# A change to a kernel

A Trainium2 kernel in Tile. Each change is traced through the code before it is run; then its result is given, and at the end why.

## The inputs

From the reference program:

~~~python
kernel_name = 'mk_adj_preln_d1_adj_512_0e1a82'
def setup_inputs(seed: int = 0):
    np.random.seed(seed)
    _w = jnp.asarray
    def _rec_inputs():
        import jax
        import jax.numpy as jnp
        _gk = jax.random.key(seed)
        x = -1.394e-06 + 0.9999 * jax.random.normal(jax.random.fold_in(_gk, 1), (32, 512, 512), jnp.float32)
        _a = jax.random.bernoulli(jax.random.fold_in(_gk, 2), 0.0078125, (32, 512, 512))
        _a = jnp.logical_or(_a, jnp.swapaxes(_a, -1, -2))
        _a = jnp.logical_or(_a, jnp.eye(512, dtype=bool))
        adj = _a.astype(jnp.int32)
        return x, adj
    x, adj = _rec_inputs()
    def _L0_gnn_setup():
        import jax, jax.numpy as jnp
        import numpy as np
        NEG_INF = -1000000000.0
        NEG_SLOPE = 0.2
        def gat_layer(x, mask, W, a_src, a_dst, bias, concat):
            B, N, _ = x.shape
            H, F = a_src.shape
            xl = (x @ W).reshape(B, N, H, F)
            asrc = jnp.einsum('bnhf,hf->bnh', xl, a_src)
            adst = jnp.einsum('bnhf,hf->bnh', xl, a_dst)
            e = jax.nn.leaky_relu(asrc[:, :, None, :] + adst[:, None, :, :], NEG_SLOPE)
            e = jnp.where(mask[..., None], e, NEG_INF)
            attn = jax.nn.softmax(e, axis=1)
            out = jnp.einsum('bsdh,bshf->bdhf', attn, xl)
            if concat:
                out = out.reshape(B, N, H * F)
            else:
                out = out.mean(axis=2)
            return out + bias
        key = jax.random.key(seed)
        ks = jax.random.split(key, 10)
        B, N, Din, Fh, H, Dout = (8, 1024, 512, 256, 4, 512)
        s = 0.05
        return {'adj': jax.random.randint(ks[0], (B, N, N), 0, 2, dtype=jnp.int32), 'x': jax.random.normal(ks[1], (B, N, Din), dtype=jnp.float32), 'W1': jax.random.normal(ks[2], (Din, H * Fh), dtype=jnp.float32) * s, 'att_src1': jax.random.normal(ks[3], (H, Fh), dtype=jnp.float32) * s, 'att_dst1': jax.random.normal(ks[4], (H, Fh), dtype=jnp.float32) * s, 'b1': jax.random.normal(ks[5], (H * Fh,), dtype=jnp.float32) * s, 'W2': jax.random.normal(ks[6], (H * Fh, Dout), dtype=jnp.float32) * s, 'att_src2': jax.random.normal(ks[7], (1, Dout), dtype=jnp.float32) * s, 'att_dst2': jax.random.normal(ks[8], (1, Dout), dtype=jnp.float32) * s, 'b2': jax.random.normal(ks[9], (Dout,), dtype=jnp.float32) * s}
    _L0_gnn_all = _L0_gnn_setup()
    _L0_gnn_in = {k: v for k, v in _L0_gnn_all.items() if k in ('W1', 'att_src1', 'att_dst1', 'b1', 'W2', 'att_src2', 'att_dst2', 'b2', )}
    del _L0_gnn_all
    return {
        "x": x,
        "adj": adj,
        "L0_gnn_W1": _L0_gnn_in["W1"],
        "L0_gnn_att_src1": _L0_gnn_in["att_src1"],
        "L0_gnn_att_dst1": _L0_gnn_in["att_dst1"],
        "L0_gnn_b1": _L0_gnn_in["b1"],
        "L0_gnn_W2": _L0_gnn_in["W2"],
        "L0_gnn_att_src2": _L0_gnn_in["att_src2"],
        "L0_gnn_att_dst2": _L0_gnn_in["att_dst2"],
        "L0_gnn_b2": _L0_gnn_in["b2"],
    }
~~~

## The kernel

This version passes the check below.

~~~python
from contextlib import ExitStack
import concourse.bass as bass
import concourse.tile as tile
from concourse import mybir
from concourse._compat import with_exitstack
from concourse.masks import make_identity
F32 = mybir.dt.float32
BF16 = mybir.dt.bfloat16
I32 = mybir.dt.int32
AF = mybir.ActivationFunctionType
OP = mybir.AluOpType
PSUM = bass.MemoryType.PSUM
DRAM = bass.MemoryType.DRAM
P = 128
EPS = 1e-5
SLOPE = 0.2
BIG = 2.0**100
def rows_of(ap, n):
    return bass.AP(tensor=ap.tensor, offset=ap.offset, ap=[[0, n], [1, ap.shape[-1]]])
@with_exitstack
def tile_gat(
    ctx: ExitStack,
    tc: tile.TileContext,
    x: bass.AP,
    adj: bass.AP,
    w1: bass.AP,
    as1: bass.AP,
    ad1: bass.AP,
    b1: bass.AP,
    w2: bass.AP,
    as2: bass.AP,
    ad2: bass.AP,
    b2: bass.AP,
    out: bass.AP,
):
    nc = tc.nc
    B, N, D = x.shape
    H, FH = as1.shape
    HF = H * FH
    DO = w2.shape[1]
    NT = N // P
    KT = D // P
    FT = HF // P
    FPH = FH // P
    W = FH + 2
    assert N == 512 and D == 512 and DO == D and FH == 256 and H == 4
    const = ctx.enter_context(tc.tile_pool(name="const", bufs=1))
    work = ctx.enter_context(tc.tile_pool(name="work", bufs=2))
    psum = ctx.enter_context(tc.tile_pool(name="psum", bufs=1, space=PSUM))
    dram = ctx.enter_context(tc.tile_pool(name="dram", bufs=2, space=DRAM))
    nc.scalar.preload_act_table_set("natural_log_exp_and_others")
    identf = const.tile([P, P], F32, name="identf")
    make_identity(nc, identf)
    identb = const.tile([P, P], BF16, name="identb")
    nc.vector.tensor_copy(identb, identf)
    diag = const.tile([P, P], BF16, name="diag")
    nc.vector.tensor_scalar_mul(diag, identf, BIG)
    half = const.tile([P, NT], F32, name="half")
    nc.vector.memset(half, -0.5)
    w1_sb = const.tile([P, KT, H, W], F32, name="w1_sb")
    KH = FT // 2
    W2H = DO // 2 + 1
    w2_sb = const.tile([P, 7, KH, W2H], F32, name="w2_sb")
    b1_sb = const.tile([P, FT], F32, name="b1_sb")
    b2_sb = const.tile([P, DO], F32, name="b2_sb")
    xl = const.tile([P, NT, H, W], F32, name="xl")
    xl2 = const.tile([P, NT, DO + 2], F32, name="xl2")
    def weights1():
        for k in range(KT):
            nc.sync.dma_start(
                w1_sb[:, k, :, 2:], w1[k * P : (k + 1) * P, :].rearrange("p (h f) -> p h f", h=H)
            )
        for h in range(H):
            for a, v in enumerate((as1, ad1)):
                bc = work.tile([P, FH], F32, tag="l", name=f"a1_{a}_{h}", bufs=3)
                nc.sync.dma_start(bc, rows_of(v[h], P))
                for k in range(KT):
                    junk = work.tile([P, FH], F32, tag="et", name=f"j1_{a}_{h}_{k}", bufs=2)
                    nc.vector.scalar_tensor_tensor(
                        junk, w1_sb[:, k, h, 2:], 1.0, bc, op0=OP.mult, op1=OP.mult,
                        accum_out=w1_sb[:, k, h, a : a + 1],
                    )
    def weights2():
        b11, b21, b22, b12 = (w2_sb[:, i] for i in (0, 1, 2, 6))
        at = {(0, 0): b11, (0, 1): b12, (1, 0): b21, (1, 1): b22}
        for (r, c), t in at.items():
            nc.sync.dma_start(
                t[:, :, 1 - c : W2H - c],
                w2[r * HF // 2 : (r + 1) * HF // 2, c * DO // 2 : (c + 1) * DO // 2].rearrange(
                    "(k p) f -> p k f", p=P
                ),
            )
        nc.sync.dma_start(b1_sb, b1.rearrange("(c p) -> p c", p=P))
        nc.sync.dma_start(b2_sb, rows_of(b2, P))
        part = const.tile([P, 2, FT, 2], F32, name="part")
        for a, v in enumerate((as2, ad2)):
            bc = work.tile([P, DO], F32, tag="l", name=f"a2_{a}", bufs=3)
            nc.sync.dma_start(bc, rows_of(v[0], P))
            for (r, c), t in at.items():
                for k in range(KH):
                    junk = work.tile([P, DO], F32, tag="et", name=f"j2_{a}_{r}_{c}_{k}", bufs=2)
                    nc.vector.scalar_tensor_tensor(
                        junk[:, : DO // 2], t[:, k, 1 - c : W2H - c], 1.0,
                        bc[:, c * DO // 2 : (c + 1) * DO // 2], op0=OP.mult, op1=OP.mult,
                        accum_out=part[:, a, r * KH + k, c : c + 1],
                    )
        for a in range(2):
            for r in range(2):
                g = part[:, a, r * KH : (r + 1) * KH, :]
                col = slice(0, 1) if a == 0 else slice(W2H - 1, W2H)
                nc.vector.tensor_add(at[r, a][:, :, col], g[:, :, 0:1], g[:, :, 1:2])
        t4, t1, t2, t3 = (w2_sb[:, i] for i in (3, 4, 5, 6))
        nc.vector.tensor_sub(t1, b12, b11)
        nc.vector.tensor_sub(t2, b22, t1)
        nc.vector.tensor_sub(t3, b22, b12)
        nc.vector.tensor_sub(t4, b21, t2)
    XT, ADJ, HT, MASK, MASKT = {}, {}, {}, {}, {}
    def load(b):
        XT[b] = []
        for t in range(NT):
            xt = work.tile([P, D], F32, tag="x", name=f"x{b}_{t}", bufs=4)
            nc.sync.dma_start(xt, x[b, t * P : (t + 1) * P, :])
            XT[b].append(xt)
    def load_adj(b):
        ADJ[b] = []
        for t in range(NT):
            a = work.tile([P, N], I32, tag="adj", name=f"adj{b}_{t}", bufs=2)
            nc.sync.dma_start(a, adj[b, t * P : (t + 1) * P, :])
            ADJ[b].append(a)
    def norm(b):
        stats = work.tile([P, NT, nc.vector.BN_STATS_DIM], F32, tag="stats", name=f"stats{b}")
        mv = work.tile([P, NT, nc.vector.BN_AGGR_DIM], F32, tag="mv", name=f"mv{b}")
        for t in range(NT):
            nc.vector.bn_stats(stats[:, t, :], XT[b][t])
            nc.vector.bn_aggr(mv[:, t, :], stats[:, t, :])
        rstd = work.tile([P, NT], F32, tag="rstd", name=f"rstd{b}")
        nc.vector.tensor_scalar_add(rstd, mv[:, :, 1], EPS)
        nc.gpsimd.tensor_tensor(rstd, rstd, half, op=OP.pow)
        yield
        HT[b] = work.tile([P, KT, N], F32, tag="ht", name=f"ht{b}", bufs=1)
        for t in range(NT):
            hn = XT[b][t]
            nc.vector.tensor_scalar(
                hn, hn, mv[:, t, 0:1], rstd[:, t : t + 1], op0=OP.subtract, op1=OP.mult
            )
            ps = psum.tile([P, KT, P], F32, tag="tp", name=f"pht{b}_{t}", bufs=2)
            for k in range(KT):
                nc.tensor.transpose(ps[:, k, :], hn[:, k * P : (k + 1) * P], identf)
            nc.scalar.activation(HT[b][:, :, t * P : (t + 1) * P], ps, AF.Relu)
            yield
        del XT[b]
    def masks(b):
        m = work.tile([P, NT, N], BF16, tag="m", name=f"m{b}", bufs=3)
        for t, a in enumerate(ADJ.pop(b)):
            nc.vector.tensor_scalar(m[:, t, :], a, 0.0, BIG, op0=OP.is_gt, op1=OP.mult)
        blocks = bass.AP(tensor=m.tensor, offset=m.offset, ap=[m.ap[0], [N + P, NT], [1, P]])
        nc.vector.tensor_max(blocks, blocks, diag[:, None, :].to_broadcast([P, NT, P]))
        MASK[b] = m
    def turned_masks(b):
        m = MASK[b]
        MASKT[b] = work.tile([P, NT, N], BF16, tag="mt", name=f"mt{b}", bufs=2)
        for d in range(NT):
            ps = psum.tile([P, N], BF16, tag="tp", name=f"pm{b}_{d}", bufs=2)
            for t in range(NT):
                nc.tensor.transpose(
                    ps[:, t * P : (t + 1) * P], m[:, t, d * P : (d + 1) * P], identb
                )
            nc.vector.tensor_scalar_add(MASKT[b][:, d, :], ps, -BIG)
            yield
    class Soft:
        def __init__(self, b, layer, cols, give):
            self.b, self.layer, self.cols_of, self.give = b, layer, cols, give
            self.g = 2 if layer == 1 else 1
            self.sc, self.lo, self.asr, self.r, self.rr, self.p = {}, {}, {}, {}, {}, {}
        def spread(self, v, rows, tag, more):
            name = f"{self.b}_{self.layer}_{more}"
            k = rows * NT
            ps = psum.tile([k, P], F32, tag="tp", name=f"p{tag}{name}", bufs=2)
            nc.tensor.transpose(ps, v, identf)
            sb = work.tile([k, P], F32, tag=f"r{tag}{k}", name=f"r{tag}{name}")
            nc.vector.tensor_copy(sb, ps)
            dr = dram.tile([k, P], F32, tag=f"d{tag}{k}", name=f"d{tag}{name}")
            nc.sync.dma_start(dr, sb)
            o = work.tile([P, 2, N], F32, tag=f"o{tag}", name=f"o{tag}{name}", bufs=2)
            nc.sync.dma_start(
                o[:, :rows].rearrange("p r n -> p (r n)"),
                bass.AP(tensor=dr.tensor, offset=dr.offset, ap=[[0, P], [1, rows * N]]),
            )
            return o
        def columns(self, i):
            n, lay = self.g, self.layer
            sc = work.tile([P, 2, n, NT], F32, tag=f"sc{lay}", name=f"sc{self.b}_{lay}_{i}", bufs=3)
            self.cols_of(sc, i)
            lo = work.tile([P, 2, n, NT], F32, tag=f"lo{lay}", name=f"lo{self.b}_{lay}_{i}", bufs=3)
            nc.vector.tensor_scalar_mul(lo[:, 0], sc[:, 0], 1.0 - SLOPE)
            nc.vector.tensor_scalar_mul(lo[:, 1], sc[:, 0], SLOPE)
            self.sc[i], self.lo[i] = sc, lo
        def rows(self, i):
            self.asr[i] = self.spread(
                self.sc[i][:, 0].rearrange("p h t -> p (h t)"), self.g, "as", i
            )
        def first(self, h):
            i, j = divmod(h, self.g)
            name = f"{self.b}_{self.layer}_{h}"
            ad = self.sc[i][:, 1, j, :]
            low = work.tile([P, NT], F32, tag="low", name=f"low{name}")
            tot = work.tile([P, NT], F32, tag="tot", name=f"tot{name}")
            for d in range(NT):
                e = work.tile([P, N], F32, tag="l", name=f"l{name}_{d}", bufs=3)
                nc.vector.tensor_scalar(e, self.asr[i][:, j, :], ad[:, d : d + 1], None, op0=OP.add)
                nc.vector.scalar_tensor_tensor(e, e, SLOPE, e, op0=OP.mult, op1=OP.max)
                nc.vector.tensor_tensor_reduce(
                    out=e, in0=e, in1=MASKT[self.b][:, d, :], scale=-1.0, scalar=BIG,
                    op0=OP.add, op1=OP.min, accum_out=low[:, d : d + 1],
                )
                nc.scalar.activation(
                    e, e, AF.Exp, bias=low[:, d : d + 1], scale=-1.0, accum_out=tot[:, d : d + 1]
                )
            nc.scalar.activation(tot, tot, AF.Ln)
            nc.vector.tensor_sub(low, low, tot)
            r = work.tile([P, 2, NT], F32, tag="r", name=f"r{name}")
            nc.vector.tensor_add(r[:, 0, :], ad, low)
            nc.vector.scalar_tensor_tensor(
                r[:, 1, :], ad, SLOPE, low, op0=OP.mult, op1=OP.add
            )
            self.r[h] = r
        def turn(self, h):
            self.rr[h] = self.spread(self.r.pop(h).rearrange("p i t -> p (i t)"), 2, "rr", h)
        def second(self, h):
            i, j = divmod(h, self.g)
            p = work.tile([P, NT, N], F32, tag="p", name=f"p{self.b}_{self.layer}_{h}", bufs=3)
            rr = self.rr.pop(h)
            lo = self.lo[i]
            for t in range(0, NT, 2):
                for u in (t, t + 1):
                    nc.vector.scalar_tensor_tensor(
                        p[:, u, :], rr[:, 0, :], lo[:, 0, j, u : u + 1], rr[:, 1, :],
                        op0=OP.add, op1=OP.max,
                    )
                    nc.scalar.activation(
                        p[:, u, :], p[:, u, :], AF.Exp, bias=lo[:, 1, j, u : u + 1]
                    )
                pp = p[:, t : t + 2, :]
                nc.vector.tensor_tensor(pp, pp, MASK[self.b][:, t : t + 2, :], op=OP.min)
            self.give(h, p)
    PS1, PS2, H1, LEFT = {}, {}, {}, {}
    def project1(b):
        ht = HT.pop(b)
        for hp in (0, 2):
            for t in range(NT):
                for h in (hp, hp + 1):
                    ps = psum.tile([P, 512], F32, tag="mm", name=f"pxl{b}_{t}_{h}", bufs=6)
                    for k in range(KT):
                        nc.tensor.matmul(
                            ps[:, :W], ht[:, k, t * P : (t + 1) * P], w1_sb[:, k, h, :],
                            start=(k == 0), stop=(k == KT - 1),
                        )
                    nc.scalar.activation(xl[:, t, h, :], ps[:, :W], AF.Copy)
                yield
    def cols1(sc, i):
        nc.vector.tensor_copy(
            sc, xl[:, :, 2 * i : 2 * i + 2, 0:2].rearrange("p t h c -> p c h t")
        )
    def gather1(b):
        H1[b] = work.tile([P, FT, N], F32, tag="h1", name=f"h1{b}", bufs=1)
        for h in range(H):
            p = PS1.pop((b, h))
            for f in range(FPH):
                g = h * FPH + f
                ps = psum.tile([P, 512], F32, tag="mm", name=f"po{b}_{g}", bufs=6)
                for s in range(NT):
                    nc.tensor.matmul(
                        ps, xl[:, s, h, 2 + f * P : 2 + (f + 1) * P], p[:, s, :],
                        start=(s == 0), stop=(s == NT - 1),
                    )
                bias = b1_sb[:, g : g + 1]
                e = work.tile([P, N], F32, tag="et", name=f"e{b}_{g}", bufs=2)
                nc.scalar.activation(e, ps, AF.Exp, bias=bias)
                nc.vector.tensor_scalar(e, e, 1.0, -1.0, op0=OP.min, op1=OP.add)
                nc.vector.scalar_tensor_tensor(
                    H1[b][:, g, :], ps, bias, e, op0=OP.add, op1=OP.max
                )
                yield
    def x2(b):
        if b < B - 1:
            return xl2
        return bass.AP(
            tensor=xl.tensor, offset=xl.offset, ap=[xl.ap[0], [DO + 2, NT], [1, DO + 2]]
        )
    def sums2(b):
        h1 = H1.pop(b)
        M = N // 2
        a11, a12 = h1[:, :KH, :M], h1[:, KH:, :M]
        a21, a22 = h1[:, :KH, M:], h1[:, KH:, M:]
        hs = work.tile([P, 3, KH, M], F32, tag="hs", name=f"hs{b}", bufs=1)
        s1, s2, s4 = (hs[:, i] for i in range(3))
        nc.vector.tensor_add(s1, a21, a22)
        nc.vector.tensor_sub(a21, a11, a21)
        nc.vector.tensor_sub(s2, s1, a11)
        nc.vector.tensor_sub(s4, a12, s2)
        LEFT[b] = {1: a11, 2: a12, 3: s4, 4: a22, 5: s1, 6: s2, 7: a21}
    RIGHT = {n: w2_sb[:, i] for i, n in enumerate((1, 2, 3, 4, 5, 6, 7))}
    def project2(b):
        left = LEFT.pop(b)
        v = x2(b)
        bank = {}
        def product(m, n, acc, first):
            if first:
                bank[m, acc] = psum.tile([P, 512], F32, tag="mm", name=f"pxm{b}_{m}{acc}", bufs=6)
            ps = bank[m, acc]
            for k in range(KH):
                nc.tensor.matmul(
                    ps[:, :W2H], left[n][:, k, m * P : (m + 1) * P], RIGHT[n][:, k, :],
                    start=(first and k == 0), stop=(k == KH - 1), skip_group_check=True,
                )
        def block(r, c, m):
            return v[:, 2 * r + m, c * W2H : (c + 1) * W2H]
        for m, n in (
            (0, 1), (0, 2), (0, 5), (1, 1), (0, 6), (1, 2), (1, 5),
            (0, 7), (1, 6), (0, 3), (0, 4), (1, 7), (1, 3), (1, 4),
        ):
            acc = {1: "a", 2: "g", 5: "b", 6: "a", 7: "a", 3: "b", 4: "a"}[n]
            product(m, n, acc, n in (1, 2, 5))
            ps = bank[m, acc][:, :W2H]
            if n in (1, 5, 6):
                to = {1: (0, 0), 5: (1, 1), 6: (0, 1)}[n]
                nc.scalar.activation(block(*to, m), ps, AF.Copy)
            elif n == 4:
                nc.scalar.activation(block(1, 0, m), ps, AF.Copy)
            else:
                to = block(*{2: (0, 0), 7: (1, 1), 3: (0, 1)}[n], m)
                nc.vector.tensor_add(to, ps, to)
            yield
    def cols2(b):
        def cols(sc, i):
            nc.vector.tensor_copy(sc[:, 0, 0, :], x2(b)[:, :, 0])
            nc.vector.tensor_copy(sc[:, 1, 0, :], x2(b)[:, :, DO + 1])
        return cols
    XR = {}
    def residual(b):
        XR[b] = []
        for d in range(0, NT, 2):
            xr = work.tile([P, 2, D], F32, tag="xr", name=f"xr{b}_{d}", bufs=2)
            for j in range(2):
                nc.sync.dma_start(xr[:, j, :], x[b, (d + j) * P : (d + j + 1) * P, :])
            XR[b].append(xr)
    def residual_bias(b):
        for xr in XR[b]:
            nc.vector.tensor_add(xr, xr, b2_sb[:, None, :].to_broadcast([P, 2, D]))
    def gather2(b):
        p = PS2.pop(b)
        v = x2(b)
        xrs = XR.pop(b)
        for d in range(NT):
            ps = psum.tile([P, 512], F32, tag="mm", name=f"po2{b}_{d}", bufs=6)
            for s in range(NT):
                nc.tensor.matmul(
                    ps, p[:, s, d * P : (d + 1) * P], v[:, s, 1 : DO + 1],
                    start=(s == 0), stop=(s == NT - 1),
                )
            to = xrs[d // 2][:, d % 2, :]
            nc.vector.tensor_tensor(to, ps, to, op=OP.add)
            nc.sync.dma_start(out[b, d * P : (d + 1) * P, :], to)
            yield
    def step(g):
        if g is not None:
            next(g, None)
    def rest(g):
        for _ in g or ():
            pass
    load(0)
    weights1()
    rest(norm(0))
    load_adj(0)
    masks(0)
    weights2()
    late = None
    def second_layer(b):
        return Soft(b, 2, cols2(b), lambda h, p: PS2.__setitem__(b, p))
    with tc.manual_schedule(engines={mybir.EngineType.PE}):
        for i in range(-1, B + 1):
            front = i + 2 < B
            nm = norm(i + 2) if front else None
            if front:
                load(i + 2)
                load_adj(i + 2)
                step(nm)
            if i >= 1:
                residual(i - 1)
            s1 = None
            if i + 1 < B:
                s1 = Soft(i + 1, 1, cols1, lambda h, p, b=i + 1: PS1.__setitem__((b, h), p))
                mt = turned_masks(i + 1)
                for n, _ in enumerate(project1(i + 1)):
                    if n == 0 and late:
                        late.turn(0)
                        late.second(0)
                    step(mt)
                    if n == 2 and 0 <= i:
                        sums2(i)
                    if n == 4 and 1 <= i:
                        residual_bias(i - 1)
                    if n == 3:
                        s1.columns(0)
                    if n == 4:
                        s1.rows(0)
                    if n == 5:
                        s1.first(0)
                    if n == 7:
                        s1.columns(1)
                        s1.first(1)
            else:
                if i < B:
                    sums2(i)
                    late.turn(0)
                late.second(0)
                residual_bias(i - 1)
            late = None
            last = i == B - 1
            plan = {}
            if s1:
                plan = {
                    1: lambda: s1.rows(1),
                    3: lambda: (s1.turn(0), s1.first(2)),
                    4: lambda: s1.second(0),
                    9: lambda: (s1.turn(1), s1.first(3)),
                    10: lambda: s1.second(1),
                    13: lambda: s1.turn(2),
                    14: lambda: s1.second(2),
                    16: lambda: s1.turn(3),
                }
            g2 = gather2(i - 1) if i >= 1 else iter(())
            c2 = project2(i) if 0 <= i < B else iter(())
            order = [g2] * 4 + [c2] * 14
            if last:
                order = [g2] * 2 + [c2] * 14 + [g2] * 2
            for n, g in enumerate(order, 1):
                next(g, None)
                if n in plan:
                    plan.pop(n)()
                if n in (2, 6, 10, 14):
                    step(nm)
                if last and n == 16:
                    late = second_layer(i)
                    late.columns(0)
                if last and n == 17:
                    late.rows(0)
                    late.first(0)
            rest(nm)
            if last:
                late.turn(0)
            if 0 <= i < B and not last:
                late = second_layer(i)
                late.columns(0)
            if i + 1 < B:
                for n, _ in enumerate(gather1(i + 1)):
                    if n == 1:
                        s1.second(3)
                    if n == 2 and late:
                        late.rows(0)
                        late.first(0)
                    if n == 4 and front:
                        masks(i + 2)
_INS = ["x", "adj"] + [
    f"L0_gnn_{n}" for n in ("W1", "att_src1", "att_dst1", "b1", "W2", "att_src2", "att_dst2", "b2")
]
def kernel(**inputs):
    import numpy as _np
    import concourse.bacc as _bacc
    import concourse.tile as _tile
    from concourse import mybir as _mybir
    from concourse.bass_utils import run_bass_kernel_spmd as _run
    nc = _bacc.Bacc("TRN2", target_bir_lowering=False, num_devices=1)
    arrays, args = {}, []
    for name in _INS:
        a = _np.ascontiguousarray(inputs[name])
        arrays[f"in_{name}_dram"] = a
        args.append(
            nc.dram_tensor(f"in_{name}_dram", a.shape, _mybir.dt.from_np(a.dtype), kind="ExternalInput").ap()
        )
    shape = inputs["x"].shape
    args.append(nc.dram_tensor("out_0_dram", shape, _mybir.dt.float32, kind="ExternalOutput").ap())
    with _tile.TileContext(nc) as tc:
        tile_gat(tc, *args)
    r = _run(nc, [arrays], core_ids=[0])
    return r.results[0]["out_0_dram"]
~~~

## The check

Each version is built for the chip and then run in the instruction-level simulator with its race detector on. The run must end, and the outputs must be finite and agree with the reference within bounds. A version can fail by a data race, a semaphore race, a deadlock, NaN or inf, wrong values, a read of memory that it has not written, or a refusal by the build. The simulator fills memory that was never written with NaN and refuses most reads of bytes that still belong to an earlier tile. Tile gives a tile its slot at its first write; tiles of one tag take their slots in the order in which the code first writes them, while other ready work may be reordered; a deadlock over slots is found when the kernel is built.

## Change 1, to the kernel above

~~~diff
--- before.py
+++ after.py
@@ -57,7 +57,8 @@
     nc.vector.tensor_scalar_mul(diag, identf, BIG)
     half = const.tile([P, NT], F32, name="half")
     nc.vector.memset(half, -0.5)
-    w1_sb = const.tile([P, KT, H, W], F32, name="w1_sb")
+    KQ = KT // 2
+    w1_sb = const.tile([P, 7, KQ, H // 2, W], F32, name="w1_sb")
     KH = FT // 2
     W2H = DO // 2 + 1
     w2_sb = const.tile([P, 7, KH, W2H], F32, name="w2_sb")
@@ -65,24 +66,39 @@
     b2_sb = const.tile([P, DO], F32, name="b2_sb")
     xl = const.tile([P, NT, H, W], F32, name="xl")
     xl2 = const.tile([P, NT, DO + 2], F32, name="xl2")
+    def halves(w_sb):
+        return {(0, 0): w_sb[:, 0], (0, 1): w_sb[:, 6], (1, 0): w_sb[:, 1], (1, 1): w_sb[:, 2]}
+    def sums_of_weights(w_sb):
+        b11, b21, b22, t4, t1, t2, t3 = (w_sb[:, i] for i in range(7))
+        nc.vector.tensor_sub(t1, t3, b11)
+        nc.vector.tensor_sub(t2, b22, t1)
+        nc.vector.tensor_sub(t3, b22, t3)
+        nc.vector.tensor_sub(t4, b21, t2)
     def weights1():
-        for k in range(KT):
-            nc.sync.dma_start(
-                w1_sb[:, k, :, 2:], w1[k * P : (k + 1) * P, :].rearrange("p (h f) -> p h f", h=H)
-            )
-        for h in range(H):
+        at = halves(w1_sb)
+        for c in range(2):
+            for r in range(2):
+                for k in range(KQ):
+                    row = (r * KQ + k) * P
+                    nc.sync.dma_start(
+                        at[r, c][:, k, :, 2:],
+                        w1[row : row + P, :].rearrange("p (j c f) -> p c j f", j=H // 2, c=2)[:, c],
+                    )
+    def scores1(j):
+        at = halves(w1_sb)
+        for c in range(2):
             for a, v in enumerate((as1, ad1)):
-                bc = work.tile([P, FH], F32, tag="l", name=f"a1_{a}_{h}", bufs=3)
-                nc.sync.dma_start(bc, rows_of(v[h], P))
-                for k in range(KT):
-                    junk = work.tile([P, FH], F32, tag="et", name=f"j1_{a}_{h}_{k}", bufs=2)
-                    nc.vector.scalar_tensor_tensor(
-                        junk, w1_sb[:, k, h, 2:], 1.0, bc, op0=OP.mult, op1=OP.mult,
-                        accum_out=w1_sb[:, k, h, a : a + 1],
-                    )
+                bc = work.tile([P, FH], F32, tag="l", name=f"a1_{a}_{j}_{c}", bufs=3)
+                nc.sync.dma_start(bc, rows_of(v[2 * j + c], P))
+                for r in range(2):
+                    for k in range(KQ):
+                        junk = work.tile([P, FH], F32, tag="xr", name=f"j1_{a}_{j}_{c}_{r}_{k}", bufs=2)
+                        nc.vector.scalar_tensor_tensor(
+                            junk, at[r, c][:, k, j, 2:], 1.0, bc, op0=OP.mult, op1=OP.mult,
+                            accum_out=at[r, c][:, k, j, a : a + 1],
+                        )
     def weights2():
-        b11, b21, b22, b12 = (w2_sb[:, i] for i in (0, 1, 2, 6))
-        at = {(0, 0): b11, (0, 1): b12, (1, 0): b21, (1, 1): b22}
+        at = halves(w2_sb)
         for (r, c), t in at.items():
             nc.sync.dma_start(
                 t[:, :, 1 - c : W2H - c],
@@ -98,7 +114,7 @@
             nc.sync.dma_start(bc, rows_of(v[0], P))
             for (r, c), t in at.items():
                 for k in range(KH):
-                    junk = work.tile([P, DO], F32, tag="et", name=f"j2_{a}_{r}_{c}_{k}", bufs=2)
+                    junk = work.tile([P, DO], F32, tag="xr", name=f"j2_{a}_{r}_{c}_{k}", bufs=2)
                     nc.vector.scalar_tensor_tensor(
                         junk[:, : DO // 2], t[:, k, 1 - c : W2H - c], 1.0,
                         bc[:, c * DO // 2 : (c + 1) * DO // 2], op0=OP.mult, op1=OP.mult,
@@ -109,11 +125,7 @@
                 g = part[:, a, r * KH : (r + 1) * KH, :]
                 col = slice(0, 1) if a == 0 else slice(W2H - 1, W2H)
                 nc.vector.tensor_add(at[r, a][:, :, col], g[:, :, 0:1], g[:, :, 1:2])
-        t4, t1, t2, t3 = (w2_sb[:, i] for i in (3, 4, 5, 6))
-        nc.vector.tensor_sub(t1, b12, b11)
-        nc.vector.tensor_sub(t2, b22, t1)
-        nc.vector.tensor_sub(t3, b22, b12)
-        nc.vector.tensor_sub(t4, b21, t2)
+        sums_of_weights(w2_sb)
     XT, ADJ, HT, MASK, MASKT = {}, {}, {}, {}, {}
     def load(b):
         XT[b] = []
@@ -177,7 +189,7 @@
             k = rows * NT
             ps = psum.tile([k, P], F32, tag="tp", name=f"p{tag}{name}", bufs=2)
             nc.tensor.transpose(ps, v, identf)
-            sb = work.tile([k, P], F32, tag=f"r{tag}{k}", name=f"r{tag}{name}")
+            sb = work.tile([k, P], F32, tag="spread", name=f"r{tag}{name}")
             nc.vector.tensor_copy(sb, ps)
             dr = dram.tile([k, P], F32, tag=f"d{tag}{k}", name=f"d{tag}{name}")
             nc.sync.dma_start(dr, sb)
@@ -244,19 +256,72 @@
                 nc.vector.tensor_tensor(pp, pp, MASK[self.b][:, t : t + 2, :], op=OP.min)
             self.give(h, p)
     PS1, PS2, H1, LEFT = {}, {}, {}, {}
-    def project1(b):
-        ht = HT.pop(b)
-        for hp in (0, 2):
+    def sums(b, a, kh, layer):
+        M = N // 2
+        a11, a12 = a[:, :kh, :M], a[:, kh:, :M]
+        a21, a22 = a[:, :kh, M:], a[:, kh:, M:]
+        hs = work.tile([P, 3, kh, M], F32, tag="hs", name=f"hs{b}_{layer}", bufs=1)
+        s1, s2, s4 = (hs[:, i] for i in range(3))
+        nc.vector.tensor_add(s1, a21, a22)
+        nc.vector.tensor_sub(a21, a11, a21)
+        nc.vector.tensor_sub(s2, s1, a11)
+        nc.vector.tensor_sub(s4, a12, s2)
+        LEFT[b, layer] = {1: a11, 2: a12, 3: s4, 4: a22, 5: s1, 6: s2, 7: a21}
+    def sevens(name, left, w_sb, kh, units, width, order):
+        bank = {}
+        for u, n in order:
+            m, right, to = units[u]
+            acc, first = {1: "a", 2: "g", 5: "b", 6: "a", 7: "a", 3: "b", 4: "a"}[n], n in (1, 2, 5)
+            if first:
+                bank[u, acc] = psum.tile([P, 512], F32, tag="mm", name=f"{name}_{u}{acc}", bufs=6)
+            ps = bank[u, acc][:, :width]
+            for k in range(kh):
+                nc.tensor.matmul(
+                    ps, left[n][:, k, m * P : (m + 1) * P], right(w_sb[:, n - 1], k),
+                    start=(first and k == 0), stop=(k == kh - 1), skip_group_check=True,
+                )
+            if n in (1, 5, 6):
+                nc.scalar.activation(to(*{1: (0, 0), 5: (1, 1), 6: (0, 1)}[n]), ps, AF.Copy)
+            elif n == 4:
+                nc.scalar.activation(to(1, 0), ps, AF.Copy)
+            else:
+                d = to(*{2: (0, 0), 7: (1, 1), 3: (0, 1)}[n])
+                nc.vector.tensor_add(d, ps, d)
+            yield
+    FOUR = (
+        (0, 1), (0, 5), (0, 2), (1, 1), (1, 2), (0, 6), (0, 3), (1, 5), (2, 1), (1, 6), (0, 7), (2, 5),
+        (3, 1), (1, 3), (1, 7), (0, 4), (2, 6), (3, 6), (2, 2), (1, 4), (3, 5), (2, 7), (3, 7), (2, 3),
+        (3, 2), (3, 3), (2, 4), (3, 4),
+    )
+    TWO = (
+        (0, 1), (1, 1), (1, 2), (1, 5), (0, 6), (1, 6), (0, 2), (0, 5), (0, 7), (1, 7), (1, 3), (0, 3),
+        (0, 4), (1, 4),
+    )
+    def project1_first():
+        ht = HT.pop(0)
+        at = halves(w1_sb)
+        for j in range(H // 2):
             for t in range(NT):
-                for h in (hp, hp + 1):
-                    ps = psum.tile([P, 512], F32, tag="mm", name=f"pxl{b}_{t}_{h}", bufs=6)
+                for c in range(2):
+                    ps = psum.tile([P, 512], F32, tag="mm", name=f"pxl0_{t}_{j}_{c}", bufs=6)
                     for k in range(KT):
                         nc.tensor.matmul(
-                            ps[:, :W], ht[:, k, t * P : (t + 1) * P], w1_sb[:, k, h, :],
+                            ps[:, :W], ht[:, k, t * P : (t + 1) * P],
+                            at[k // KQ, c][:, k % KQ, j, :],
                             start=(k == 0), stop=(k == KT - 1),
                         )
-                    nc.scalar.activation(xl[:, t, h, :], ps[:, :W], AF.Copy)
+                    nc.scalar.activation(xl[:, t, 2 * j + c, :], ps[:, :W], AF.Copy)
                 yield
+    def project1(b):
+        units = [
+            (
+                m,
+                lambda w, k, j=j: w[:, k, j, :],
+                lambda r, c, m=m, j=j: xl[:, 2 * r + m, 2 * j + c, :],
+            )
+            for j in range(H // 2) for m in range(2)
+        ]
+        yield from sevens(f"pxl{b}", LEFT.pop((b, 1)), w1_sb, KQ, units, W, FOUR)
     def cols1(sc, i):
         nc.vector.tensor_copy(
             sc, xl[:, :, 2 * i : 2 * i + 2, 0:2].rearrange("p t h c -> p c h t")
@@ -274,7 +339,7 @@
                         start=(s == 0), stop=(s == NT - 1),
                     )
                 bias = b1_sb[:, g : g + 1]
-                e = work.tile([P, N], F32, tag="et", name=f"e{b}_{g}", bufs=2)
+                e = work.tile([P, N], F32, tag="xr", name=f"e{b}_{g}", bufs=2)
                 nc.scalar.activation(e, ps, AF.Exp, bias=bias)
                 nc.vector.tensor_scalar(e, e, 1.0, -1.0, op0=OP.min, op1=OP.add)
                 nc.vector.scalar_tensor_tensor(
@@ -287,50 +352,17 @@
         return bass.AP(
             tensor=xl.tensor, offset=xl.offset, ap=[xl.ap[0], [DO + 2, NT], [1, DO + 2]]
         )
-    def sums2(b):
-        h1 = H1.pop(b)
-        M = N // 2
-        a11, a12 = h1[:, :KH, :M], h1[:, KH:, :M]
-        a21, a22 = h1[:, :KH, M:], h1[:, KH:, M:]
-        hs = work.tile([P, 3, KH, M], F32, tag="hs", name=f"hs{b}", bufs=1)
-        s1, s2, s4 = (hs[:, i] for i in range(3))
-        nc.vector.tensor_add(s1, a21, a22)
-        nc.vector.tensor_sub(a21, a11, a21)
-        nc.vector.tensor_sub(s2, s1, a11)
-        nc.vector.tensor_sub(s4, a12, s2)
-        LEFT[b] = {1: a11, 2: a12, 3: s4, 4: a22, 5: s1, 6: s2, 7: a21}
-    RIGHT = {n: w2_sb[:, i] for i, n in enumerate((1, 2, 3, 4, 5, 6, 7))}
     def project2(b):
-        left = LEFT.pop(b)
         v = x2(b)
-        bank = {}
-        def product(m, n, acc, first):
-            if first:
-                bank[m, acc] = psum.tile([P, 512], F32, tag="mm", name=f"pxm{b}_{m}{acc}", bufs=6)
-            ps = bank[m, acc]
-            for k in range(KH):
-                nc.tensor.matmul(
-                    ps[:, :W2H], left[n][:, k, m * P : (m + 1) * P], RIGHT[n][:, k, :],
-                    start=(first and k == 0), stop=(k == KH - 1), skip_group_check=True,
-                )
-        def block(r, c, m):
-            return v[:, 2 * r + m, c * W2H : (c + 1) * W2H]
-        for m, n in (
-            (0, 1), (0, 2), (0, 5), (1, 1), (0, 6), (1, 2), (1, 5),
-            (0, 7), (1, 6), (0, 3), (0, 4), (1, 7), (1, 3), (1, 4),
-        ):
-            acc = {1: "a", 2: "g", 5: "b", 6: "a", 7: "a", 3: "b", 4: "a"}[n]
-            product(m, n, acc, n in (1, 2, 5))
-            ps = bank[m, acc][:, :W2H]
-            if n in (1, 5, 6):
-                to = {1: (0, 0), 5: (1, 1), 6: (0, 1)}[n]
-                nc.scalar.activation(block(*to, m), ps, AF.Copy)
-            elif n == 4:
-                nc.scalar.activation(block(1, 0, m), ps, AF.Copy)
-            else:
-                to = block(*{2: (0, 0), 7: (1, 1), 3: (0, 1)}[n], m)
-                nc.vector.tensor_add(to, ps, to)
-            yield
+        units = [
+            (
+                m,
+                lambda w, k: w[:, k, :],
+                lambda r, c, m=m: v[:, 2 * r + m, c * W2H : (c + 1) * W2H],
+            )
+            for m in range(2)
+        ]
+        yield from sevens(f"pxm{b}", LEFT.pop((b, 2)), w2_sb, KH, units, W2H, TWO)
     def cols2(b):
         def cols(sc, i):
             nc.vector.tensor_copy(sc[:, 0, 0, :], x2(b)[:, :, 0])
@@ -368,99 +400,130 @@
     def rest(g):
         for _ in g or ():
             pass
+    def at_step(plan, n):
+        for f in plan.pop(n, ()):
+            f()
+    def finish(plan):
+        for n in sorted(plan):
+            at_step(plan, n)
+    def first_layer(b):
+        return Soft(b, 1, cols1, lambda h, p: PS1.__setitem__((b, h), p))
+    def second_layer(b):
+        return Soft(b, 2, cols2(b), lambda h, p: PS2.__setitem__(b, p))
     load(0)
     weights1()
+    load_adj(0)
     rest(norm(0))
-    load_adj(0)
+    scores1(0)
     masks(0)
-    weights2()
-    late = None
-    def second_layer(b):
-        return Soft(b, 2, cols2(b), lambda h, p: PS2.__setitem__(b, p))
+    scores1(1)
     with tc.manual_schedule(engines={mybir.EngineType.PE}):
+        load(1)
+        load_adj(1)
+        nm, mt, s1 = norm(1), turned_masks(0), first_layer(0)
+        for n, _ in enumerate(project1_first()):
+            if n >= 4:
+                step(mt)
+            if n == 3:
+                s1.columns(0)
+            if n == 4:
+                s1.rows(0)
+        weights2()
+        sums_of_weights(w1_sb)
+        s1.columns(1)
+        step(nm)
+        s1.first(0)
+        s1.rows(1)
+        step(nm)
+        s1.turn(0)
+        s1.first(1)
+        s1.second(0)
+        step(nm)
+        s1.turn(1)
+        s1.first(2)
+        s1.second(1)
+        step(nm)
+        late = None
         for i in range(-1, B + 1):
             front = i + 2 < B
-            nm = norm(i + 2) if front else None
-            if front:
-                load(i + 2)
-                load_adj(i + 2)
-                step(nm)
-            if i >= 1:
-                residual(i - 1)
-            s1 = None
-            if i + 1 < B:
-                s1 = Soft(i + 1, 1, cols1, lambda h, p, b=i + 1: PS1.__setitem__((b, h), p))
-                mt = turned_masks(i + 1)
-                for n, _ in enumerate(project1(i + 1)):
-                    if n == 0 and late:
-                        late.turn(0)
-                        late.second(0)
-                    step(mt)
-                    if n == 2 and 0 <= i:
-                        sums2(i)
-                    if n == 4 and 1 <= i:
-                        residual_bias(i - 1)
-                    if n == 3:
-                        s1.columns(0)
-                    if n == 4:
-                        s1.rows(0)
-                    if n == 5:
-                        s1.first(0)
-                    if n == 7:
-                        s1.columns(1)
-                        s1.first(1)
-            else:
+            last = i == B - 1
+            if i >= 0:
+                if front:
+                    load(i + 2)
+                    load_adj(i + 2)
+                    nm = norm(i + 2)
+                    step(nm)
+                if i >= 1:
+                    residual(i - 1)
+                if i + 1 < B:
+                    s1 = first_layer(i + 1)
+                    mt = turned_masks(i + 1)
+                    plan = {n: [lambda: step(mt)] for n in (4, 8, 12, 16)}
+                    if late:
+                        plan[2] = [lambda: late.turn(0), lambda: late.second(0)]
+                    if i >= 1:
+                        plan[14] = [lambda: residual_bias(i - 1)]
+                    plan[20] = [lambda: s1.columns(0)]
+                    plan[24] = [lambda: s1.rows(0), lambda: s1.first(0)]
+                    plan[28] = [lambda: s1.columns(1), lambda: s1.first(1)]
+                    for n, _ in enumerate(project1(i + 1), 1):
+                        at_step(plan, n)
+                else:
+                    s1 = None
+                    residual_bias(i - 1)
+                plan = {}
                 if i < B:
-                    sums2(i)
-                    late.turn(0)
-                late.second(0)
-                residual_bias(i - 1)
-            late = None
-            last = i == B - 1
-            plan = {}
-            if s1:
-                plan = {
-                    1: lambda: s1.rows(1),
-                    3: lambda: (s1.turn(0), s1.first(2)),
-                    4: lambda: s1.second(0),
-                    9: lambda: (s1.turn(1), s1.first(3)),
-                    10: lambda: s1.second(1),
-                    13: lambda: s1.turn(2),
-                    14: lambda: s1.second(2),
-                    16: lambda: s1.turn(3),
-                }
-            g2 = gather2(i - 1) if i >= 1 else iter(())
-            c2 = project2(i) if 0 <= i < B else iter(())
-            order = [g2] * 4 + [c2] * 14
-            if last:
-                order = [g2] * 2 + [c2] * 14 + [g2] * 2
-            for n, g in enumerate(order, 1):
-                next(g, None)
-                if n in plan:
-                    plan.pop(n)()
-                if n in (2, 6, 10, 14):
-                    step(nm)
-                if last and n == 16:
+                    plan[1] = [lambda: sums(i, H1.pop(i), KH, 2)]
+                if s1:
+                    for n, f in (
+                        (1, lambda: s1.rows(1)),
+                        (3, lambda: s1.turn(0)), (3, lambda: s1.first(2)),
+                        (4, lambda: s1.second(0)),
+                        (9, lambda: s1.turn(1)), (9, lambda: s1.first(3)),
+                        (10, lambda: s1.second(1)),
+                        (13, lambda: s1.turn(2)),
+                        (14, lambda: s1.second(2)),
+                        (16, lambda: s1.turn(3)),
+                    ):
+                        plan.setdefault(n, []).append(f)
+                if front:
+                    for n in (2, 6, 10, 14):
+                        plan.setdefault(n, []).append(lambda: step(nm))
+                order = [gather2(i - 1) if i >= 1 else iter(())] * 4
+                if last:
+                    at_step(plan, 1)
+                    plan = {
+                        14: [lambda: late.columns(0)],
+                        15: [lambda: late.rows(0), lambda: late.first(0)],
+                        18: [lambda: late.turn(0), lambda: late.second(0)],
+                    }
+                    late = second_layer(i)
+                    order = [project2(i)] * 14 + order
+                elif i < B:
+                    order += [project2(i)] * 14
+                for n, g in enumerate(order, 1):
+                    next(g, None)
+                    at_step(plan, n)
+                if i < B and not last:
                     late = second_layer(i)
                     late.columns(0)
-                if last and n == 17:
-                    late.rows(0)
-                    late.first(0)
-            rest(nm)
-            if last:
-                late.turn(0)
-            if 0 <= i < B and not last:
-                late = second_layer(i)
-                late.columns(0)
             if i + 1 < B:
+                plan = {}
+                if late:
+                    plan[2] = [lambda: late.rows(0), lambda: late.first(0)]
+                if i + 2 == B:
+                    plan[6] = [lambda: late.turn(0)]
+                    plan[7] = [lambda: late.second(0)]
+                if i < 0:
+                    plan[0] = [lambda: s1.turn(2), lambda: s1.first(3), lambda: s1.second(2)]
+                    plan[2] = [lambda: s1.turn(3), lambda: s1.second(3)]
+                else:
+                    plan[1] = [lambda: s1.second(3)]
+                if front:
+                    plan.setdefault(3, []).append(lambda: sums(i + 2, HT.pop(i + 2), KQ, 1))
+                    plan.setdefault(4, []).append(lambda: masks(i + 2))
                 for n, _ in enumerate(gather1(i + 1)):
-                    if n == 1:
-                        s1.second(3)
-                    if n == 2 and late:
-                        late.rows(0)
-                        late.first(0)
-                    if n == 4 and front:
-                        masks(i + 2)
+                    at_step(plan, n)
 _INS = ["x", "adj"] + [
     f"L0_gnn_{n}" for n in ("W1", "att_src1", "att_dst1", "b1", "W2", "att_src2", "att_dst2", "b2")
 ]
~~~

### Trace

1. The hunks, in order.
 - `w1_sb` becomes `[P, 7, KQ, 2, W]`: four blocks plus t1..t4.
 - `halves` and `sums_of_weights` are new; `weights1` loads the blocks and `scores1(j)` fills columns 0 and 1, with scratch under tag "xr".
 - `weights2` uses those helpers; its scratch also moves to "xr".
 - `spread` uses one tag "spread".
 - `sums` serves both layers (tag "hs"); `sevens` runs the products on PSUM tag "mm"; `project1_first` keeps the plain product for batch 0.
 - `gather1` moves `e` from "et" to "xr".
 - `project2` goes through `sevens`.
 - The driver is rewritten: a prologue for batches 0 and 1, then plans per step. `rest(nm)` is gone from the loop.

2. Space. Is there room? `w1_sb` goes from 4·4·258·4 = 16512 to 7·2·2·258·4 = 28896 bytes per partition. Constants: 512+256+256+16+28896+28784+32+2048+16512+8224+128 = 85664. Work: l 6144, x 8192, adj 4096, stats/mv/rstd 288, ht 8192, m 12288, mt 8192, spread 1024, oas and orr 16384, sc/lo 576, low/tot/r 128, p 24576, h1 16384, hs 12288, xr 8192, together 126944. Total 212608; rounding tiles up to 32 bytes adds about 128, giving 212736. The Trainium skill's SBUF page gives about 208 KiB = 212992 usable. It fits, tightly.

3. Weight blocks. Does `at[r, c][:, k, j, 2:]` receive head 2j+c? The view `p (j c f) -> p c j f` with `[:, c]` gives columns (2j+c)·256 onward, which matches `v[2 * j + c]` and `xl[:, ..., 2 * j + c, :]`. `scores1(0)` and `scores1(1)` both precede `project1_first`, so columns 0 and 1 exist for all heads.

4. `sums_of_weights`: in the list b11, b21, b22, t4, t1, t2, t3, index 6 first holds b12. t1 = b12−b11, t2 = b22−t1, t3 = b22−b12 in place, t4 = b21−t2. For `w1_sb` it overwrites b12 after `project1_first` has emitted its reads of `at[.., 1]`; Tile tracks that write-after-read.

5. `sevens`, unit 0 of `FOUR`: 1 opens a and copies to (0,0); 5 opens b and copies to (1,1); 2 opens g and adds to (0,0); 6 adds into a and copies to (0,1); 3 adds into b and adds to (0,1); 7 extends a and adds to (1,1); 4 extends a and copies to (1,0). Unit 1 has 1,2,5,6,3,7,4; units 2 and 3 also put 5 before 7 and 6 before 3. Each destination is copied before it is added to. After a group's first product, matmuls have `start` False, and each accumulator is its own bank, so no `first_mm` clears another group's bits.

6. Banks. Live accumulators in `FOUR` peak at (3,1): a0, a1, b1, a2, b2, a3 = 6, equal to `bufs=6`. Then (1,3) ends b1 and (0,4) ends a0 before g2 and b3 open. `TWO` stays under six. "mm" plus two "tp" banks is eight.

7. Late lambdas. `late` in `plan[2]` during project1 is the previous iteration's object and is used before rebinding. For i = B−2, `plan[6]` and `plan[7]` finish `late` in `gather1`, which has yields n = 0..7. At i = B−1 the 18 entries reach keys 14, 15 and 18. These bindings resolve.

8. The generator `norm`. Who writes every column of `HT[b]` before `sums(b, HT.pop(b), ...)` reads it? `norm` yields once after `rstd`, then once after each of t = 0..3, so five `next` calls are needed to emit the fourth `nc.scalar.activation(HT[b][:, :, t * P : (t + 1) * P], ps, AF.Relu)`.

9. Middle trip, i = 0: `nm = norm(2)`, `step(nm)`, then steps at n = 2, 6, 10, 14 of an order of 18 entries (gather2 is empty for i = 0 but the entries remain). That is five steps: rstd, t = 0, 1, 2, 3. `HT[2]` is complete before `gather1(1)` calls `sums(2, ...)`. Batch 0 is drained by `rest(norm(0))`.

10. First trip, batch 1. The prologue sets `nm, mt, s1 = norm(1), ...` with no step beside it. Inside `project1_first` only `step(mt)` is called, n = 4..7. Afterwards `step(nm)` stands after `s1.columns(1)`, after `s1.rows(1)`, after `s1.second(0)`, and after `s1.second(1)`: four calls. They emit rstd, t = 0, t = 1, t = 2. Columns 384:512 of `HT[1]` are not yet written.

11. Does anything emit the fifth call before the read? At i = −1, the `if i >= 0:` block is skipped, so no `step(nm)` is reached. `gather1(0)` runs with `plan[3]` holding `sums(i + 2, HT.pop(i + 2), KQ, 1)` = `sums(1, HT.pop(1), 2, 1)`; plan keys 0, 2 and 4 hold `turn`, `first`, `second`, `masks`, none of which touches `nm`. At i = 0 `nm` is rebound to `norm(2)`, so the fourth trip of `norm(1)` is never emitted at all.

12. What `sums` reads: M = 256, `a21 = a[:, :2, 256:]`, `a22 = a[:, 2:, 256:]`, and `nc.vector.tensor_add(s1, a21, a22)` covers columns 256..511. Columns 256..383 came from t = 2; 384..511 have no writer under the name `ht1`. Tag "ht" has `bufs=1`, so those bytes last belonged to `ht0`, already popped by `project1_first`. The read is of another tile's bytes or unwritten ones, on every schedule.

13. Remaining places, briefly. "hs" with one slot: layer 1 of batch i+1 is consumed by `project1` before `sums(i, H1.pop(i), KH, 2)` writes it again, so the order of first writes agrees with use. "xr" of two: `gather1`'s `e` tiles come after `gather2` has emitted the residual tiles' uses. Neither shows a cycle.

14. Weighing: the deliberate parts (blocks, accumulators, bank count) hold, and space is tight but fits by the sum. The missing fifth step of `norm(1)` is certain and is met when `sums(1, ...)` reads `ht1`, before any output. The forecast is a refused read of bytes that tile never wrote; NaN or wrong values would only follow if that read were let through.

Verdict before the run: it reads memory that it has not written, or goes out of bounds (chance of passing: 4 in 100).

### Result

The version read memory that it had not written, or went out of bounds.

~~~text
RuntimeError: Attempt to read data for sbuf tensor ht1_528 (id: 131) accessed memory that's potentially conflicting with
  - ht0_121 (line 152, id: 27)
~~~

## Trying a fix

Step 10 found this fault, with 11 and 12 following it to the read. In the message, `ht1_528` (id 131) is the tile read; line 152 and id 27 belong to `ht0_121`, the earlier owner of the single "ht" slot. The repair must supply the fifth advance of `norm(1)` before `gather1(0)`.

~~~diff
--- before.py
+++ after.py
@@ -422,4 +422,5 @@
         load_adj(1)
         nm, mt, s1 = norm(1), turned_masks(0), first_layer(0)
+        step(nm)
         for n, _ in enumerate(project1_first()):
             if n >= 4:
~~~

The added step emits the statistics and `rstd` of batch 1, as the middle trips do at creation. The four later steps then emit t = 0..3, all after `project1_first` has emitted its reads of `ht0`, so `sums(1, ...)` reads four written column blocks. No tag is added and the space total stays. Batch 1's statistics come earlier, within two "stats" slots. The remaining risk is a race or wrong value in the rewritten schedule that this refusal hid. Chance of passing: 88 in 100.

The patched version passed the check.

The run confirms that the fifth call lets `sums(1, ...)` read written columns and that no second fault shows; nothing was run on a chip. It cures the fault, since t = 3 gets its writer, with no extra wait and no part of the change given up. One word is false: that the fifth advance must come "before `gather1(0)`" asks for more than is needed, as `sums` runs only at n = 3 of that loop. No other trip needs mending.

## Why change 1 failed

A generator writes only what its `next` calls reach, so each batch's calls must cover every yield up to the last write before the first read. That rule comes from the code of `norm`. In the passing kernel each trip that created a `norm` made five calls, one `step(nm)` beside the loads and four at n = 2, 6, 10 and 14, and `rest(nm)` stood behind them as a drain. On a chip (not run) the code would take stale batch-0 values into batch 1, so a chip would be harmed too.

The trace in hindsight. The verdict before the run was right. Steps 8, 10, 11 and 12 decided it, and the message settles step 12's alternative in favour of another tile's bytes. One false word: step 10 says "only `step(mt)` is called" inside `project1_first`; the driver's loop over it also runs `s1.columns(0)` at n = 3 and `s1.rows(0)` at n = 4, though neither advances `nm`. The space total of step 2, 212608 and 212736 after rounding, recounts; it takes the unprinted `BN_STATS_DIM` and `BN_AGGR_DIM` as 6 and 2. The six banks of step 6 recount as well. The patched version passed with one added `step(nm)`, which bears out the count of five.

To carry over. When a change drops a drain such as `rest(nm)` and leaves only counted `step` calls on a generator, count the yields and the calls for each batch separately, the prologue's batch included, up to the first read of what the generator writes.
